# A change to a kernel

A Trainium2 kernel in raw Bass. Each change is traced through the code before it is run; then its result is given, and at the end why.

## The inputs

From the reference program:

~~~python
kernel_name = 'mk_perceiver_d2_seqx_r4_64f019'
~~~

The reference program's inputs, by name, type and shape:

~~~text
x: float32 [16, 64, 256]
ctx_1024: float32 [16, 256, 256]
mask_BxS2_ik0: int32 [16, 256]
L0_xattn_ln_l_w: float32 [256]
L0_xattn_ln_l_b: float32 [256]
L0_xattn_ln_c_w: float32 [256]
L0_xattn_ln_c_b: float32 [256]
L0_xattn_Wq: float32 [256, 1024]
L0_xattn_Wkv: float32 [256, 2048]
L0_xattn_Wo: float32 [1024, 256]
L0_xattn_bo: float32 [256]
L0_attn_wq: float32 [256, 64]
L0_attn_bq: float32 [64]
L0_attn_wqc: float32 [64, 128]
L0_attn_bqc: float32 [128]
L0_attn_wqr: float32 [256, 128]
L0_attn_bqr: float32 [128]
L0_attn_wkv: float32 [256, 64]
L0_attn_bkv: float32 [64]
L0_attn_wkr: float32 [256, 128]
L0_attn_bkr: float32 [128]
L0_attn_wkc: float32 [64, 128]
L0_attn_bkc: float32 [128]
L0_attn_wv: float32 [64, 256]
L0_attn_bv: float32 [256]
L0_attn_wo: float32 [256, 256]
L0_attn_bo: float32 [256]
L0_ffn_ln1_g: float32 [256]
L0_ffn_ln1_b: float32 [256]
L0_ffn_ln2_g: float32 [256]
L0_ffn_ln2_b: float32 [256]
L0_ffn_Wq: float32 [256, 256]
L0_ffn_Wk: float32 [256, 256]
L0_ffn_Wv: float32 [256, 256]
L0_ffn_Wo: float32 [256, 256]
L0_ffn_Wg: float32 [256, 8]
L0_ffn_W1: float32 [8, 256, 1024]
L0_ffn_b1: float32 [8, 1024]
L0_ffn_W2: float32 [8, 1024, 256]
L0_ffn_b2: float32 [8, 256]
L1_xattn_Wq: float32 [256, 256]
L1_xattn_bq: float32 [256]
L1_xattn_Wk: float32 [256, 256]
L1_xattn_bk: float32 [256]
L1_xattn_Wv: float32 [256, 256]
L1_xattn_bv: float32 [256]
L1_xattn_Wo: float32 [256, 256]
L1_xattn_bo: float32 [256]
L1_attn_W_Q: float32 [256, 256]
L1_attn_W_K: float32 [256, 256]
L1_attn_W_V: float32 [256, 256]
L1_attn_W_O: float32 [256, 256]
L1_ffn_k0: bool [512, 1024]
L1_ffn_k1: bool [1024, 1024]
L1_ffn_k2: bool [1024, 256]
L1_ffn_s0: float32 []
L1_ffn_s1: float32 []
L1_ffn_s2: float32 []
~~~

## The kernel

This version passes the check below. Parts that the changes do not touch are left out, as marked.

~~~python
from contextlib import ExitStack
import numpy as np
import concourse.bass as bass
from concourse import mybir
F32 = mybir.dt.float32
F32R = mybir.dt.float32r
BF16 = mybir.dt.bfloat16
U8 = mybir.dt.uint8
U32 = mybir.dt.uint32
I32 = mybir.dt.int32
ALU = mybir.AluOpType
ACT = mybir.ActivationFunctionType
AX_X = mybir.AxisListType.X
P = 128
B, N, D, S = 16, 64, 256, 256
T = B * N // P
KD = D // P
H = 16
INNER = 1024
E, F = 8, 1024
FT = F // P
# ... lines 22 to 25 left out
COLS = {}
# ... lines 27 to 31 left out
def build(nc, a, out, upto=9):
    with ExitStack() as ctx:
        at = [(nc.sbuf_base + 31) // 32 * 32]
        def sb(name, shape, dt=F32):
            size = int(np.prod(shape[1:])) * (1 if dt == U8 else 2 if dt == BF16 else 4)
            here = at[0]
            at[0] += (size + 31) // 32 * 32
            assert at[0] <= nc.sbuf_usable_end, (name, at[0])
            return nc.alloc_sbuf_tensor_at(name, shape, dt, offset=here)
        def sem(name):
            return ctx.enter_context(nc.semaphore(name))
        ps = ctx.enter_context(nc.psum_tensor("ps", [P, 8, 512], F32))
# ... lines 44 to 61 left out
        ln_ve = sb("ln_ve", [P, 5])
# ... lines 63 to 68 stand in the diff
        mark = at[0]
# ... lines 70 to 73 left out
            g["lat"] = sb(tag + "lat", [P, D])
# ... lines 75 to 84 left out
            g["rinv"] = sb(tag + "rinv", [P, 2, 4])
            g["nmax"] = sb(tag + "nmax", [P, 2, 4])
            return g
        X0 = cross_buffers("x0", 8, INNER)
# ... lines 89 to 94 left out
        hT = sb("hT", [P, KD, P])
        qT = sb("qT", [P, KD, P])
        kTs = sb("kTs", [P, KD, P])
        cqkvT = sb("cqkvT", [P, P])
# ... lines 99 to 103 left out
        vbd = [sb(f"vbd{i}", [P, 2, 8, 2, 16]) for i in range(2)]
# ... lines 105 to 109 left out
        ffw0 = sb("ffw0", [P, KD, F], F32R)
        ffw1 = sb("ffw1", [P, FT, F], F32R)
        ffw2 = sb("ffw2", [P, FT, D], F32R)
        ffraw = sb("ffraw", [P, 2, 2, F], U8)
# ... lines 114 to 133 left out
        X1 = cross_buffers("x1", KD, D, h1_at)
# ... lines 135 to 142 left out
        ld = {k: sem("ld_" + k) for k in ("x", "const", "x0w", "mla", "sq0", "sq1", "xw", "pad", "wg", "b2")}
# ... lines 144 to 146 left out
        setup = sem("setup")
# ... lines 148 to 154 stand in the diff
            with e.Fori(0, T // 2 - 1) as i:
                for s in range(2):
# ... lines 157 to 162 stand in the diff
                last = nc.vector.bn_stats(ln_st[:, i, :], src)
            last.then_inc(ln_stats, 1)
            dve.wait_ge(ln_stats, idx + 1)
            dve.sem_inc(dve_go, 1)
            for i in range(len(srcs)):
                last = nc.vector.bn_aggr(ln_mv[:, i, :], ln_st[:, i, :])
            last.then_inc(ln_aggr, 1)
        def ln_rstd_pool(pool, k, idx):
            pool.wait_ge(ln_aggr, idx + 1)
            nc.gpsimd.tensor_tensor(ln_ve[:, 0:k], ln_mv[:, 0:k, 1], eps[:, 0:k], ALU.add).then_inc(ln_eps, 1)
            pool.wait_ge(ln_eps, idx + 1)
            nc.gpsimd.tensor_tensor(ln_rs[:, 0:k], ln_ve[:, 0:k], neghalf[:, 0:k], ALU.pow).then_inc(ln_rstd, 1)
        def ln_apply(dve, srcs, dsts, idx):
            dve.wait_ge(ln_rstd, idx + 1)
# ... lines 177 to 182 stand in the diff
                fill_done0 = sem(f"x{l}_fill_done0")
# ... lines 184 to 201 left out
                y_done = sem(f"x{l}_y_done")
# ... lines 203 to 209 stand in the diff
            c.first = {k: c.fills.index(k) for k in ("cT", "lat", "k", "v", "q")}
            c.kg = 8 if l == 0 else KD
            c.fill_done, c.fill_free = (c.fill_done0, c.fill_done1), (c.fill_free0, c.fill_free1)
# ... lines 213 to 220 stand in the diff
                kind, i, bank, m = c.fills[j], j - c.first[c.fills[j]], j % 2, c.per * t + j // 2
# ... lines 222 to 231 stand in the diff
                    for tok in range(4):
                        last = nc.tensor.transpose(dst[:, tok * P:tok * P + P], src[:, tok, i * P:i * P + P], ident)
                elif kind == "lat":
                    last = nc.tensor.transpose(dst[:, 0:P], g["lat"][:, i * P:i * P + P], ident)
# ... lines 236 to 278 left out
            def pad2(t, b):
                one = padneg[:, bass.ds(2 * t + b, 1), :]
# ... lines 281 to 290 left out
            def values(t, s, un):
# ... lines 292 to 297 left out
                for j in range(4):
                    p = 4 * hf + j
                    for kt in range(2):
                        if l == 0:
                            dst, w = ps[:, XV, j * P:j * P + P], g["v"][s][:, 2 * b + kt, p * P:p * P + P]
                        else:
                            dst, w = ps[32 * j:32 * j + 32, XV, 0:P], g["v"][s][:, 2 * b + kt, p * 32:p * 32 + 32]
                        last = nc.tensor.matmul(dst, w, g["pT"][un % 2][:, 2 * j + kt, :], start=(kt == 0), stop=(kt == 1))
                last.then_inc(c.pv_done, 1)
            def project(t):
                pe.wait_ge(c.y_free, t + 1)
                pe.wait_ge(c.pv_free, 4 * t + 5)
                for k in range(c.kg):
                    last = nc.tensor.matmul(ps[:, XY, 0:D], g["attT"][:, k, :], g["wo"][:, k, :], start=(k == 0), stop=(k == c.kg - 1))
                last.then_inc(c.y_done, 1)
# ... lines 313 to 318 left out
            def step(t, s, nxt):
# ... lines 320 to 331 left out
        def evacuate(eng, c, t, s, j):
            g, l = c.g, c.l
            kind, i, bank, m = c.fills[j], j - c.first[c.fills[j]], j % 2, c.per * t + j // 2
            src = ps[:, XF[bank], :]
# ... lines 336 to 365 left out
        def act_cross(act, c):
            g, l = c.g, c.l
            def exps(t, un):
                n, slot = 4 * t + un, un % 2
                act.wait_ge(c.clip_done, n + 1)
                for j in range(4):
# ... lines 372 to 374 left out
                    else:
                        if j == 0:
                            act.wait_ge(c.p_free, n + 1)
                        last = nc.scalar.activation(g["p"][slot][:, j, :], ps[:, XS + j // 2, (j % 2) * S:(j % 2) * S + S], ACT.Exp,
                                                    bias=g["nmax"][:, slot, j:j + 1], scale=0.25, accum_out=g["sum"][:, slot, j:j + 1])
# ... lines 380 to 391 left out
            def step(t, s, nxt):
# ... lines 393 to 403 left out
                    move_pT(t, un)
# ... lines 405 to 411 stand in the diff
                    srcs = [g["cin"][:, s, k, :] for k in range(4)] + [xt]
# ... lines 413 to 429 stand in the diff
                        for bank in range(2):
                            dve.wait_ge(c.fill_free[bank], c.per * t + c.first["k"] // 2 + 1)
# ... lines 432 to 458 left out
            def pick(t, un):
# ... lines 460 to 467 left out
                else:
                    nc.vector.tensor_scalar(g["pv0"][:, :], ps[:, XV, 0:N], par_of[:, 0:1], vec("xbv", hf), ALU.mult, ALU.add).then_inc(c.pv0_done, 1)
# ... lines 470 to 481 stand in the diff
                for s in range(2):
# ... lines 483 to 496 left out
            def step(t, s, nxt, more):
                for un in range(4):
# ... lines 499 to 514 left out
                    if more and un < 3:
                        if un == 1:
# ... lines 517 to 536 stand in the diff
                nc.gpsimd.tensor_tensor(g["p"][slot][:, :, :], g["p"][slot][:, :, :],
                                        g["rinv"][:, slot, :].rearrange("p (j o) -> p j o", o=1).broadcast_to((P, 4, S)),
                                        ALU.mult).then_inc(c.norm_done, 1)
# ... lines 540 to 544 left out
            with pool.Fori(0, T // 2 - 1) as i:
                for s in range(2):
                    t = 2 * i + s
                    scale_p(t, 1)
                    norm(t + 2, 0)
                    scale_p(t, 2)
# ... lines 551 to 560 stand in the diff
            lat_ps = sem("sa_lat_ps")
            lat = sem("sa_lat")
# ... lines 563 to 565 left out
            rope = sem("sa_rope")
# ... lines 567 to 573 stand in the diff
            max = sem("sa_max")
# ... lines 575 to 577 left out
            rinv = sem("sa_rinv")
            norm = sem("sa_norm")
# ... lines 580 to 584 left out
            y_free = sem("sa_y_free")
# ... lines 586 to 602 stand in the diff
                    last.then_inc(SA.lat_ps, 1)
# ... lines 604 to 608 left out
                    pe.wait_ge(SA.lat, g + 1)
# ... lines 610 to 634 stand in the diff
                pe.wait_ge(SA.kbd, g + 1)
# ... lines 636 to 643 left out
            def probs_T(t):
                g = g0 + t
                pe.wait_ge(SA.norm, g + 1)
                for j in range(8):
                    last = nc.tensor.transpose(ps[:, 5 + j // 4, (j % 4) * P:(j % 4) * P + P],
                                               pr[:, 2 * j:2 * j + 2, :].rearrange("p h n -> p (h n)"), ident)
                last.then_inc(SA.pT_ps, 1)
            def values(t, s):
                g = g0 + t
                pe.wait_ge(SA.pT, g + 1)
                pe.wait_ge(SA.vbd, g + 2)
                pe.wait_ge(SA.y_free, g + 1)
                for j in range(8):
                    for b in range(2):
                        last = nc.tensor.matmul(ps[32 * (j % 4):32 * (j % 4) + 32, 7, (j // 4) * P + 64 * b:(j // 4) * P + 64 * b + 64],
                                                vbd[s][:, b, j, :, :].rearrange("p a d -> p (a d)"), prT[:, j, 64 * b:64 * b + 64],
                                                start=True, stop=True, skip_group_check=True)
                last.then_inc(SA.att_ps, 1)
# ... lines 662 to 667 left out
                last.then_inc(SA.y_ps, 1)
# ... lines 669 to 687 stand in the diff
                act.wait_ge(SA.hT_ps, g0 + t + 1)
                if L == 1:
                    for k in range(KD):
                        last = nc.scalar.activation(hT[:, k, :], ps[:, 0, k * P:k * P + P], ACT.Identity, bias=vec("ln1_b", k), scale=vec("ln1_g", k))
# ... lines 692 to 710 stand in the diff
                nc.scalar.activation(pr[:, :, :], pr[:, :, :], ACT.Exp, scale=0.25).then_inc(SA.exp, 1)
            def probs_T(t):
                act.wait_ge(SA.pT_ps, g0 + t + 1)
# ... lines 714 to 746 stand in the diff
                cos, sin = cst[:, C_COS:C_COS + P], cst[:, C_SIN:C_SIN + P]
                for i, (bias, tab) in enumerate((("bqr", cos), ("bqs", sin), ("bkr", cos), ("bks", sin))):
                    last = nc.vector.scalar_tensor_tensor(rope[:, i, :], ps[:, 2, i * P:i * P + P], vec(bias), tab, ALU.add, ALU.mult)
                last.then_inc(SA.roped0, 1)
                dve.wait_ge(SA.roped0, g + 1)
# ... lines 752 to 759 stand in the diff
                last.then_inc(SA.vbd, 1)
            def spread_k(t):
# ... lines 762 to 768 stand in the diff
                        last = nc.vector.tensor_tensor(kbd[:, hf, b, :, :], src.rearrange("p (o n) -> p o n", o=1).broadcast_to((P, 8, N)),
                                                       head_of.rearrange("p (h o) -> p h o", o=1).broadcast_to((P, 8, N)), ALU.mult)
                last.then_inc(SA.kbd, 1)
            def softmax_a(t):
                g = g0 + t
                sc = ps[:, 3:5, :].rearrange("p a (h n) -> p (a h) n", n=N)
                dve.wait_ge(SA.s_ps, g + 1)
                nc.vector.tensor_reduce(smax[:, :], sc, AX_X, ALU.max).then_inc(SA.max, 1)
                dve.wait_ge(SA.max, g + 1)
                nc.vector.tensor_tensor(pr[:, :, :], sc, smax[:, :].rearrange("p (h o) -> p h o", o=1).broadcast_to((P, H, N)),
                                        ALU.subtract).then_inc(SA.sub, 1)
            def softmax_b(t):
                g = g0 + t
                dve.wait_ge(SA.exp, g + 1)
                nc.vector.tensor_reduce(ssum[:, :], pr[:, :, :], AX_X, ALU.add).then_inc(SA.sum, 1)
                dve.wait_ge(SA.sum, g + 1)
                nc.vector.reciprocal(srinv[:, :], ssum[:, :]).then_inc(SA.rinv, 1)
            def attention(t):
                dve.wait_ge(SA.att_ps, g0 + t + 1)
                if L == 0:
                    for k in range(KD):
                        last = nc.vector.tensor_scalar(sattT[:, k, :], ps[:, 7, k * P:k * P + P], vec("bv0", k), None, ALU.add)
# ... lines 791 to 797 stand in the diff
                dve.wait_ge(SA.y_ps, g + 1)
                first = ut if L == 1 else xt
                nc.vector.tensor_tensor(first, ps[:, 7, 256:512], first, ALU.add).then_inc(SA.y_free, 1)
                dve.wait_ge(SA.y_free, g + 2)
                if L == 0:
                    nc.vector.tensor_tensor(xt, xt, rows[:, 1, :], ALU.add).then_inc(SA.x_done, 1)
                elif L == 1:
# ... lines 805 to 867 stand in the diff
            router_ps = sem("mo_router_ps")
# ... lines 869 to 881 left out
            w1_free = sem("mo_w1_free")
# ... lines 883 to 891 stand in the diff
                last.then_inc(MO.mT_ps, 1)
            tiles(pe, lambda t, s, nxt: rows_T(t, s))
# ... lines 894 to 929 left out
            def step(e, s, nxt):
                hidden(e, s, 1)
                outputs(e, s, 0)
                if nxt:
                    hidden(e + 1, 1 - s, 0)
                outputs(e, s, 1)
            tiles(pe, step)
        def act_moe(act):
            act.sem_inc(MO.mT, 2)
            act.sem_inc(MO.w1_free, 4)
            def rows_T(t, s, nxt):
                act.wait_ge(MO.mT_ps, t + 1)
                act.sem_inc(act_go, 1)
                for k in range(KD):
                    last = nc.scalar.activation(mT[:, k, bass.ds(t * P, P)], ps[:, s, k * P:k * P + P], ACT.Identity,
                                                bias=vec("ln2_b", k), scale=vec("ln2_g", k))
                last.then_inc(MO.mT, 1)
# ... lines 947 to 954 left out
            def hidden(e, s, c):
                for f in range(FT):
                    act.wait_ge(MO.w1_ps, 16 * e + 8 * c + f + 1)
                    act.sem_inc(act_go, 1)
                    nc.scalar.activation(h1[c][:, f, :], ps[:, f % 4, :], ACT.Gelu_apprx_tanh,
                                         bias=col[:, bass.ds(e * FT + (COLS["b1"][0] + f), 1)]).then_inc(MO.w1_free, 1)
            def step(e, s, nxt):
                for c in range(2):
# ... lines 963 to 973 stand in the diff
                if nxt:
# ... lines 975 to 1016 left out
            dve.sem_inc(MO.w2_free, 4)
            def step(e, s, nxt):
                for c in range(2):
                    for i in range(4):
                        n = 8 * e + 4 * c + i
                        dve.wait_ge(MO.w2_ps, n + 1)
# ... lines 1023 to 1033 stand in the diff
            xT_hi = sem("ff_xT_hi")
# ... lines 1035 to 1042 left out
        PIECES = [("w0", 0), ("w0", 1), ("w1", 0), ("w1", 1), ("w1", 2), ("w1", 3), ("w2", 0)]
        def pool_ff_weights(pool):
            for n, (w, i) in enumerate(PIECES):
# ... lines 1046 to 1049 left out
                if w == "w1":
                    last = nc.gpsimd.tensor_scalar(ffw1[:, 2 * i:2 * i + 2, :], raw[:, :, :], 2.0, -1.0, ALU.mult, ALU.add)
# ... lines 1052 to 1071 stand in the diff
                    last.then_inc(FF.xT_ps, 1)
# ... lines 1073 to 1092 left out
        def act_ff(act):
            act.sem_inc(FF.r_free, 4)
            act.wait_ge(FF.scale, 2)
            with act.Fori(0, 2) as c:
# ... lines 1097 to 1099 left out
                for layer in range(2):
                    for f in range(FT):
                        n = 16 * c + 8 * layer + f
                        act.wait_ge(FF.r_ps, n + 1)
# ... lines 1104 to 1110 stand in the diff
                dve.sem_inc(k, v)
            dve.wait_ge(SA.y_free, 3 * T + 1)
# ... lines 1113 to 1122 stand in the diff
                for layer, dst in enumerate((f0, f1)):
                    for f in range(FT):
                        n = 16 * c + 8 * layer + f
                        dve.wait_ge(FF.r_free, n + 5)
                        nc.vector.tensor_copy(dst[0][:, f, :], fh[f % 2][:, :]).then_inc(FF.hi, 1)
                        dve.wait_ge(FF.hi, n + 1)
                        nc.vector.tensor_tensor(dst[1][:, f, :], fh[f % 2][:, :], dst[0][:, f, :].bitcast(F32), ALU.subtract).then_inc(FF.split, 1)
                        dve.wait_ge(FF.split, n + 1)
                        dve.sem_inc(FF.h_free, 1)
                for i in range(4):
# ... lines 1133 to 1140 stand in the diff
                sp.dma_start(dst, src).then_inc(s, 16)
            def weight(name):
                return a[name].rearrange("(k p) n -> p k n", p=P)
            def ctx_tile(l, t, s):
                sp.dma_start((X0, X1)[l]["cin"][:, s, :, :], y_at[bass.ds(t, 1), :, :, :].rearrange("o p k d -> p (o k) d")).then_inc(ld_ctx[l][s], 16)
            def expert(e, s):
                sp.dma_start(ew1[s][:, :, :], a["L0_ffn_W1"][bass.ds(e, 1), :, :].rearrange("o (k p) n -> p (o k) n", p=P)).then_inc(ld_e[s], 16)
                sp.dma_start(ew2[s][:, :, :], a["L0_ffn_W2"][bass.ds(e, 1), :, :].rearrange("o (k p) n -> p (o k) n", p=P)).then_inc(ld_e[s], 16)
# ... lines 1149 to 1161 left out
            sp.wait_ge(pool_setup, 4)
# ... lines 1163 to 1168 left out
            for i, w in enumerate("QKVO"):
# ... lines 1170 to 1176 stand in the diff
            sp.wait_ge(pool_setup, 6)
            whole(b2[0:E, :], a["L0_ffn_b2"], ld["b2"])
            for i, w in enumerate(("Wq", "Wk", "Wv", "Wo")):
                whole(xw[:, :, i, :], weight("L1_xattn_" + w), ld["xw"])
# ... lines 1181 to 1187 stand in the diff
                elif w == "w1":
                    whole(ffraw[:, n % 2, :, :], weight("L1_ffn_k1")[:, 2 * i:2 * i + 2, :], ld_ff[n % 2])
                else:
                    whole(ffraw[:, n % 2, :, :].rearrange("p a n -> p (a n)").rearrange("p (k d) -> p k d", d=D), weight("L1_ffn_k2"), ld_ff[n % 2])
            if upto >= 2:
                with sp.Fori(0, E // 2 - 1) as i:
                    for s in range(2):
                        sp.wait_ge(MO.w2_ps, 8 * (2 * i + s) + 8)
# ... lines 1196 to 1206 left out
            if upto >= 5:
                for c in range(2):
                    sp.wait_ge(FF.y_free, 4 * c + 6)
                    sp.dma_start(out_v[:, 4 * c:4 * c + 4, :], x[:, 4 * c:4 * c + 4, :]).then_inc(stored, 16)
            else:
                s_, v_ = [(X[0].x_done, T), (SA.x_done, T), (MO.w2_free, 8 * E + 4), (X[1].x_done, T), (SA.y_free, 3 * T + 1)][upto]
                sp.wait_ge(s_, v_)
                sp.dma_start(out_v[:, 0:4, :], x[:, 0:4, :]).then_inc(stored, 16)
                sp.dma_start(out_v[:, 4:8, :], x[:, 4:8, :]).then_inc(stored, 16)
            if upto < 5:
                for k, v in (("b2", 16), ("xw", 64), ("wg", 16), ("sq0", 64), ("sq1", 64), ("mla", 160)):
                    sp.wait_ge(ld[k], v)
# ... lines 1219 to 1226 stand in the diff
            nc.gpsimd.memset(eps[:, :], EPS).then_inc(pool_setup, 1)
# ... lines 1228 to 1232 left out
            pool.wait_ge(X[0].x_done, T)
            nc.gpsimd.memset(b2[:, :], 0.0).then_inc(pool_setup, 1)
            pool.wait_ge(ld["pad"], 16)
            nc.gpsimd.tensor_scalar(padneg[0:1, :, :], maskrow[0:1, :, :], 0.0, NEG, ALU.is_equal, ALU.mult).then_inc(pool_setup, 1)
            nc.gpsimd.memset(gate[:, :, :], 0.0).then_inc(pool_setup, 1)
            if upto >= 1:
# ... lines 1239 to 1252 stand in the diff
            act_cross(act, X[0])
# ... lines 1254 to 1344 left out
~~~

## The check

Each version is built for the chip and then run in the instruction-level simulator with its race detector on. The run must end, and the outputs must be finite and agree with the reference within bounds. A version can fail by a data race, a semaphore race, a deadlock, NaN or inf, wrong values, a read of memory that it has not written, or a refusal by the build. The simulator fills memory that was never written with NaN and refuses most reads of bytes that still belong to an earlier tile.

## Change 1, to the kernel above

~~~diff
--- before.py
+++ after.py
@@ -63,6 +63,12 @@
         ln_rs = sb("ln_rs", [P, 5])
         neghalf = sb("neghalf", [P, 5])
         eps = sb("eps", [P, 5])
+        rn_st = sb("rn_st", [P, 6])
+        rn_cur = sb("rn_cur", [P, 2, 2])
+        rn_tmp = sb("rn_tmp", [P, 2, 4])
+        rn_mean = sb("rn_mean", [P, T])
+        rn_rs = sb("rn_rs", [P, T])
+        rn_rs2 = sb("rn_rs2", [P, T])
         def vec(name, i=0):
             at0, _ = COLS[name]
             return col[:, at0 + i:at0 + i + 1]
@@ -148,7 +154,8 @@
         pool_setup = sem("pool_setup")
         ln_stats, ln_aggr, ln_eps, ln_rstd = (sem(k) for k in ("ln_stats", "ln_aggr", "ln_eps", "ln_rstd"))
         ln_done = sem("ln_done")
-        dve_go, act_go = sem("dve_go"), sem("act_go")
+        dve_go, act_go, pool_go = sem("dve_go"), sem("act_go"), sem("pool_go")
+        rn_stats, rn_aggr, rn_eps, rn_twice, rn_rstd, rn_done = (sem(k) for k in ("rn_stats", "rn_aggr", "rn_eps", "rn_twice", "rn_rstd", "rn_done"))
         stored = sem("stored")
         block = ctx.enter_context(nc.Block())
         def tiles(e, step):
@@ -157,6 +164,12 @@
                     step(2 * i + s, s, True)
             step(T - 2, 0, True)
             step(T - 1, 1, False)
+        def tiles2(e, step):
+            with e.Fori(0, T // 2 - 1) as i:
+                for s in range(2):
+                    step(2 * i + s, s, True, True)
+            step(T - 2, 0, True, False)
+            step(T - 1, 1, False, False)
         def ln_statistics(dve, srcs, idx):
             dve.sem_inc(dve_go, 1)
             for i, src in enumerate(srcs):
@@ -177,6 +190,39 @@
             for i, (src, dst) in enumerate(zip(srcs, dsts)):
                 last = nc.vector.tensor_scalar(dst, src, ln_mv[:, i, 0:1], ln_rs[:, i:i + 1], ALU.subtract, ALU.mult)
             last.then_inc(ln_done, 1)
+        ROW_BASE = {k: i * T for i, k in enumerate(("mla", "ffn", "moe", "x1", "attn", "mlp"))}
+        def row_statistics(dve, src, s, idx):
+            dve.wait_ge(rn_rstd, idx + 1)
+            dve.sem_inc(dve_go, 1)
+            nc.vector.bn_stats(rn_st[:, :], src).then_inc(rn_stats, 1)
+            dve.wait_ge(rn_stats, idx + 1)
+            dve.sem_inc(dve_go, 1)
+            nc.vector.bn_aggr(rn_cur[:, s, :], rn_st[:, :]).then_inc(rn_aggr, 1)
+        def row_rstd(pool, t, s, phase):
+            idx = ROW_BASE[phase] + t
+            var, one, tmp = rn_cur[:, s, 1:2], bass.ds(t, 1), rn_tmp[:, s, :]
+            pool.wait_ge(rn_aggr, idx + 1)
+            nc.gpsimd.tensor_tensor(tmp[:, 0:1], var, eps[:, 0:1], ALU.add).then_inc(rn_eps, 1)
+            nc.gpsimd.tensor_copy(rn_mean[:, one], rn_cur[:, s, 0:1])
+            pool.wait_ge(rn_eps, idx + 1)
+            if phase != "ffn":
+                pool.sem_inc(pool_go, 1)
+                nc.gpsimd.tensor_tensor(rn_rs[:, one], tmp[:, 0:1], neghalf[:, 0:1], ALU.pow).then_inc(rn_rstd, 1)
+                return
+            rs, v2, rs2 = tmp[:, 1:2], tmp[:, 2:3], tmp[:, 3:4]
+            for i, (dst, p, q, op) in enumerate(((rs, tmp[:, 0:1], neghalf[:, 0:1], ALU.pow), (v2, var, rs, ALU.mult), (v2, v2, rs, ALU.mult),
+                                                 (v2, v2, eps[:, 0:1], ALU.add), (rs2, v2, neghalf[:, 0:1], ALU.pow))):
+                nc.gpsimd.tensor_tensor(dst, p, q, op).then_inc(rn_twice, 1)
+                pool.wait_ge(rn_twice, 5 * t + i + 1)
+            pool.sem_inc(pool_go, 1)
+            nc.gpsimd.tensor_copy(rn_rs[:, one], rs)
+            nc.gpsimd.tensor_tensor(rn_rs2[:, one], rs2, rs, ALU.mult).then_inc(rn_rstd, 1)
+        def row_apply(dve, t, src, dsts, phase):
+            idx, one = ROW_BASE[phase] + t, bass.ds(t, 1)
+            dve.wait_ge(rn_rstd, idx + 3)
+            for dst, rs in zip(dsts, (rn_rs, rn_rs2)):
+                last = nc.vector.tensor_scalar(dst, src, rn_mean[:, one], rs[:, one], ALU.subtract, ALU.mult)
+            last.then_inc(rn_done, 1)
         XS, XF, XT, XV, XY = 0, (2, 3), (4, 5), 6, 7
         def cross(l):
             class c:
@@ -203,7 +249,7 @@
                 y_free = sem(f"x{l}_y_free")
                 x_done = sem(f"x{l}_x_done")
                 q_spread = sem(f"x{l}_q_spread")
-            c.l, c.g = l, (X0, X1)[l]
+            c.l, c.g, c.next = l, (X0, X1)[l], ("mla", "attn")[l]
             c.fills = ["cT"] * 2 + ["lat"] * 2 + ["q"] * 2 + (["k"] * 8 + ["v"] * 8 if l == 0 else ["k"] * 2 + ["v"] * 2)
             c.groups = ((0, 8), (8, 12), (12, 16), (16, 22)) if l == 0 else ((0, 6), (6, 7), (7, 8), (8, 10))
             c.per = len(c.fills) // 2
@@ -213,8 +259,6 @@
             c.pT_done, c.pT_free = (c.pT_done0, c.pT_done1), (c.pT_free0, c.pT_free1)
             return c
         X = [cross(0), cross(1)]
-        LN_BASE = {"x0": 0, "mla": 2 * T, "ffn": 3 * T, "moe": 5 * T, "x1": 6 * T, "attn": 7 * T, "mlp": 8 * T}
-        LN_COUNT = 9 * T
         def pe_cross(pe, c):
             g, l = c.g, c.l
             def fill(t, s, j):
@@ -222,10 +266,10 @@
                 dst = ps[:, XF[bank], :]
                 if j == 0:
                     if l == 0:
-                        pe.wait_ge(ln_done, LN_BASE["x0"] + 2 * t + 2)
+                        pe.wait_ge(ln_done, 2 * t + 2)
                     else:
                         pe.wait_ge(ld_ctx[1][s], 8 * (t - s) + 16)
-                        pe.wait_ge(ln_done, LN_BASE["x1"] + t + 1)
+                        pe.wait_ge(rn_done, ROW_BASE["x1"] + t + 1)
                 pe.wait_ge(c.fill_free[bank], m + 1)
                 if kind == "cT":
                     src = g["cn"] if l == 0 else g["cin"][:, s]
@@ -405,7 +449,6 @@
             tiles(act, step)
         def dve_cross(dve, c):
             g, l = c.g, c.l
-            base = LN_BASE["x0" if l == 0 else "x1"]
             def norm(t, s, part):
                 xt = x[:, bass.ds(t, 1), :].rearrange("p a d -> p (a d)")
                 if l == 0:
@@ -413,17 +456,15 @@
                     dsts = [g["cn"][:, k, :] for k in range(4)] + [g["lat"][:, :]]
                     if part == 0:
                         dve.wait_ge(ld_ctx[0][s], 8 * (t - s) + 16)
-                        ln_statistics(dve, srcs, base + 2 * t)
+                        ln_statistics(dve, srcs, 2 * t)
                     elif part == 1:
-                        ln_apply(dve, srcs, dsts, base + 2 * t)
-                        dve.wait_ge(ln_done, base + 2 * t + 1)
-                        ln_statistics(dve, [g["lat"][:, :]], base + 2 * t + 1)
+                        ln_apply(dve, srcs, dsts, 2 * t)
+                        dve.wait_ge(ln_done, 2 * t + 1)
+                        ln_statistics(dve, [g["lat"][:, :]], 2 * t + 1)
                     else:
-                        ln_apply(dve, [g["lat"][:, :]], [g["lat"][:, :]], base + 2 * t + 1)
-                elif part == 0:
-                    ln_statistics(dve, [xt], base + t)
+                        ln_apply(dve, [g["lat"][:, :]], [g["lat"][:, :]], 2 * t + 1)
                 elif part == 1:
-                    ln_apply(dve, [xt], [g["lat"][:, :]], base + t)
+                    row_apply(dve, t, xt, [g["lat"][:, :]], "x1")
             def spread_q(t, s):
                 for i in range(KD):
                     if i == 0:
@@ -470,12 +511,16 @@
                     dve.wait_ge(c.pv0_done, n + 1)
                     last = nc.vector.scalar_tensor_tensor(g["attT"][:, hf, cols], ps[:, XV, N:2 * N], par_of[:, 1:2], g["pv0"][:, :], ALU.mult, ALU.add)
                 last.then_inc(c.pv_free, 1)
-            def residual(t):
+            def residual(t, s):
                 xt = x[:, bass.ds(t, 1), :].rearrange("p a d -> p (a d)")
                 dve.wait_ge(c.y_done, t + 1)
                 nc.vector.tensor_tensor(xt, ps[:, XY, 0:D], xt, ALU.add).then_inc(c.y_free, 1)
                 dve.wait_ge(c.y_free, t + 2)
                 nc.vector.tensor_tensor(xt, xt, rows[:, 0 if l == 0 else 2, :], ALU.add).then_inc(c.x_done, 1)
+                dve.wait_ge(c.x_done, t + 1)
+                row_statistics(dve, xt, s, ROW_BASE[c.next] + t)
+            if l == 0:
+                dve.sem_inc(rn_rstd, 2)
             for k, v in ((c.fill_free[1], 1), (c.s_free, 1), (c.pT_free[1], 1), (c.pv_free, 1), (c.y_free, 1), (c.p_free, 2)):
                 dve.sem_inc(k, v)
             if l == 0:
@@ -517,20 +562,13 @@
                             dve.wait_ge(c.fill_done[0], c.per * (t + 1) + 2)
                             dve.wait_ge(c.fill_done[1], c.per * (t + 1) + 2)
                         norm(t + 2, s, un)
-                residual(t)
-            with dve.Fori(0, T // 2 - 1) as i:
-                for s in range(2):
-                    step(2 * i + s, s, True, True)
-            step(T - 2, 0, True, False)
-            step(T - 1, 1, False, False)
+                residual(t, s)
+            tiles2(dve, step)
         def pool_cross(pool, c):
             g, l = c.g, c.l
-            base = LN_BASE["x0" if l == 0 else "x1"]
             def norm(t, part):
                 if l == 0:
-                    ln_rstd_pool(pool, (5, 1)[part], base + 2 * t + part)
-                elif part == 0:
-                    ln_rstd_pool(pool, 1, base + t)
+                    ln_rstd_pool(pool, (5, 1)[part], 2 * t + part)
             def scale_p(t, un):
                 n, slot = 4 * t + un, un % 2
                 pool.wait_ge(c.rinv_done, n + 1)
@@ -551,10 +589,14 @@
                     norm(t + 2, 1)
                     scale_p(t, 3)
                     scale_p(t + 1, 0)
+                    row_rstd(pool, t, s, c.next)
             for un in range(1, 8):
                 scale_p(T - 2 + un // 4, un % 4)
+                if un == 4:
+                    row_rstd(pool, T - 2, 0, c.next)
+            row_rstd(pool, T - 1, 1, c.next)
         y_at = ctx_views(a["ctx_1024"])
-        LAYERS = ("mla", "ffn", "attn")
+        LAYERS, NEXT = ("mla", "ffn", "attn"), ("ffn", "moe", "mlp")
         class SA:
             hT_ps = sem("sa_hT_ps")
             hT = sem("sa_hT")
@@ -567,7 +609,8 @@
             qk_ps = sem("sa_qk_ps")
             q_ps = sem("sa_q_ps")
             q = sem("sa_q")
-            kv_ps = sem("sa_kv_ps")
+            k_ps = sem("sa_k_ps")
+            v_ps = sem("sa_v_ps")
             kbd = sem("sa_kbd")
             vbd = sem("sa_vbd")
             s_ps = sem("sa_s_ps")
@@ -586,17 +629,17 @@
             x_done = sem("sa_x_done")
         def pe_self(pe, L):
             sq = w_sq[0 if L == 1 else 1]
-            per = 2 if L == 1 else 1
-            base, g0 = LN_BASE[LAYERS[L]], T * L
+            g0, v_bank = T * L, 1 if L == 0 else 2
             def rows_T(t):
-                pe.wait_ge(ln_done, base + per * t + per)
+                pe.wait_ge(rn_done, ROW_BASE[LAYERS[L]] + t + 1)
+                if not isinstance(t, int) or t > 0:
+                    pe.wait_ge(SA.q, g0 + t)
                 for k in range(KD):
                     last = nc.tensor.transpose(ps[:, 0, k * P:k * P + P], h[:, k * P:k * P + P], ident)
                 last.then_inc(SA.hT_ps, 1)
-            def project(t, s):
+            def project_qk(t):
                 g = g0 + t
                 pe.wait_ge(SA.hT, g + 1)
-                pe.wait_ge(SA.vbd, g + 1)
                 if L == 0:
                     for k in range(KD):
                         last = nc.tensor.matmul(ps[:, 0, 256:384], w_mla[:, k, 0:P], hT[:, k, :], start=(k == 0), stop=(k == 1))
@@ -610,25 +653,25 @@
                     nc.tensor.matmul(ps[:, 0, 384:512], w_mlac[:, 0:P], cqkvT[:, :], start=True, stop=True)
                     nc.tensor.matmul(ps[:, 0, 0:P], w_mlac[:, P:2 * P], cqkvT[:, :], start=True, stop=True).then_inc(SA.q_ps, 1)
                 else:
-                    for i in range(KD):
-                        for k in range(KD):
-                            last = nc.tensor.matmul(ps[:, 0, 256 + i * P:384 + i * P], sq[:, k, 0, i * P:i * P + P], hT[:, k, :],
-                                                    start=(k == 0), stop=(k == 1))
-                    last.then_inc(SA.q_ps, 1)
-                    for i in range(KD):
-                        for k in range(KD):
-                            nc.tensor.matmul(ps[:, 1, i * P:i * P + P], sq[:, k, 1, i * P:i * P + P], hT[:, k, :],
-                                             start=(k == 0), stop=(k == 1))
+                    for bank, at0, w, done in ((1, 0, 1, SA.k_ps), (0, 256, 0, SA.q_ps)):
+                        for i in range(KD):
+                            for k in range(KD):
+                                last = nc.tensor.matmul(ps[:, bank, at0 + i * P:at0 + i * P + P], sq[:, k, w, i * P:i * P + P], hT[:, k, :],
+                                                        start=(k == 0), stop=(k == 1))
+                        last.then_inc(done, 1)
+            def project_v(t):
+                g = g0 + t
+                pe.wait_ge(SA.vbd, g + 1)
                 ks = 1 if L == 0 else KD
                 for b in range(2):
                     for k in range(ks):
                         for par in range(2):
                             w = w_mlac[:, 2 * P:2 * P + D] if L == 0 else sq[:, k, 2, :]
                             v_in = cqkvT[:, 64 * b:64 * b + 64] if L == 0 else hT[:, k, 64 * b:64 * b + 64]
-                            last = nc.tensor.matmul(ps[64 * par:64 * par + 64, 1, 256 + P * b:256 + P * b + P], v_in,
+                            last = nc.tensor.matmul(ps[64 * par:64 * par + 64, v_bank, 256 + P * b:256 + P * b + P], v_in,
                                                     w.rearrange("p (j a d) -> p a j d", a=2, d=16)[:, par, :, :],
                                                     start=(k == 0), stop=(k == ks - 1), skip_group_check=True)
-                last.then_inc(SA.kv_ps, 1)
+                last.then_inc(SA.v_ps, 1)
             def scores(t):
                 g = g0 + t
                 pe.wait_ge(SA.q, g + 1)
@@ -669,19 +712,25 @@
             pe.wait_ge(ld["mla"] if L == 0 else ld["sq0"] if L == 1 else ld["sq1"], 160 if L == 0 else 64)
             pe.wait_ge(setup, 5)
             rows_T(0)
-            project(0, 0)
+            project_qk(0)
+            project_v(0)
+            rows_T(1)
             scores(0)
-            def step(t, s, nxt):
-                if nxt:
-                    rows_T(t + 1)
+            project_qk(1)
+            project_v(1)
+            def step(t, s, nxt, more):
                 probs_T(t)
-                if nxt:
-                    project(t + 1, 1 - s)
-                values(t, s)
+                if more:
+                    rows_T(t + 2)
                 if nxt:
                     scores(t + 1)
+                if more:
+                    project_qk(t + 2)
+                values(t, s)
+                if more:
+                    project_v(t + 2)
                 output(t)
-            tiles(pe, step)
+            tiles2(pe, step)
         def act_self(act, L):
             g0 = T * L
             def rows_T(t):
@@ -692,19 +741,19 @@
                 else:
                     last = nc.scalar.activation(hT[:, :, :], ps[:, 0, 0:256], ACT.Copy)
                 last.then_inc(SA.hT, 1)
+            def latent(t):
+                act.wait_ge(SA.lat_ps, g0 + t + 1)
+                nc.scalar.activation(cqkvT[:, :], ps[:, 0, 256:384], ACT.Gelu, bias=vec("bqkv")).then_inc(SA.lat, 1)
             def project(t):
                 g = g0 + t
+                act.wait_ge(SA.q_ps, g + 1)
                 if L == 0:
-                    act.wait_ge(SA.lat_ps, g + 1)
-                    nc.scalar.activation(cqkvT[:, :], ps[:, 0, 256:384], ACT.Gelu, bias=vec("bqkv")).then_inc(SA.lat, 1)
-                    act.wait_ge(SA.q_ps, g + 1)
                     nc.scalar.activation(qT[:, 0, :], ps[:, 0, 384:512], ACT.Gelu, bias=vec("bqc"))
                     nc.scalar.activation(kTs[:, 0, :], ps[:, 0, 0:P], ACT.Gelu, bias=vec("bkc"))
                     act.wait_ge(SA.rope, g + 1)
                     nc.scalar.activation(qT[:, 1, :], rope[:, 0, :], ACT.Gelu)
                     nc.scalar.activation(kTs[:, 1, :], rope[:, 2, :], ACT.Gelu).then_inc(SA.q, 1)
                 else:
-                    act.wait_ge(SA.q_ps, g + 1)
                     nc.scalar.activation(qT[:, :, :], ps[:, 0, 256:512], ACT.Copy).then_inc(SA.q, 1)
             def exps(t):
                 act.wait_ge(SA.sub, g0 + t + 1)
@@ -714,33 +763,34 @@
                 for i in range(2):
                     last = nc.scalar.activation(prT[:, 4 * i:4 * i + 4, :], ps[:, 5 + i, :], ACT.Copy)
                 last.then_inc(SA.pT, 1)
-            rows_T(0)
-            project(0)
-            exps(0)
-            def step(t, s, nxt):
+            for t in range(2):
+                rows_T(t)
+                if L == 0:
+                    latent(t)
+                project(t)
+                if t == 0:
+                    exps(t)
+            def step(t, s, nxt, more):
+                probs_T(t)
+                if more:
+                    rows_T(t + 2)
+                    if L == 0:
+                        latent(t + 2)
+                    else:
+                        project(t + 2)
                 if nxt:
-                    rows_T(t + 1)
-                probs_T(t)
-                if nxt:
-                    project(t + 1)
                     exps(t + 1)
-            tiles(act, step)
+                if more and L == 0:
+                    project(t + 2)
+            tiles2(act, step)
         def dve_self(dve, L, x_sem, x_val):
-            per = 2 if L == 1 else 1
-            base, g0 = LN_BASE[LAYERS[L]], T * L
-            def norm_a(t):
-                xt = x[:, bass.ds(t, 1), :].rearrange("p a d -> p (a d)")
-                ln_statistics(dve, [xt], base + per * t)
-            def norm_b(t):
+            g0 = T * L
+            def norm(t):
                 xt = x[:, bass.ds(t, 1), :].rearrange("p a d -> p (a d)")
                 ut = u[:, bass.ds(t, 1), :].rearrange("p a d -> p (a d)")
                 if not isinstance(t, int) or g0 + t > 0:
                     dve.wait_ge(SA.hT_ps, g0 + t)
-                ln_apply(dve, [xt], [ut if L == 1 else h[:, :]], base + per * t)
-                if L == 1:
-                    dve.wait_ge(ln_done, base + per * t + 1)
-                    ln_statistics(dve, [ut], base + per * t + 1)
-                    ln_apply(dve, [ut], [h[:, :]], base + per * t + 1)
+                row_apply(dve, t, xt, [ut, h[:, :]] if L == 1 else [h[:, :]], LAYERS[L])
             def rotate(t):
                 g = g0 + t
                 dve.wait_ge(SA.rope_ps, g + 1)
@@ -752,8 +802,8 @@
                 nc.vector.tensor_tensor(rope[:, 0, :], rope[:, 0, :], rope[:, 1, :], ALU.add)
                 nc.vector.tensor_tensor(rope[:, 2, :], rope[:, 2, :], rope[:, 3, :], ALU.add).then_inc(SA.rope, 1)
             def spread_v(t, s):
-                dve.wait_ge(SA.kv_ps, g0 + t + 1)
-                v = ps[:, 1, 256:512].rearrange("p (b j d) -> p b j d", b=2, j=8)
+                dve.wait_ge(SA.v_ps, g0 + t + 1)
+                v = ps[:, 1 if L == 0 else 2, 256:512].rearrange("p (b j d) -> p b j d", b=2, j=8)
                 for par in range(2):
                     r = slice(64 * par, 64 * par + 64)
                     last = nc.vector.tensor_copy(vbd[s][r, :, :, par, :], v[r, :, :, :])
@@ -762,7 +812,7 @@
                 if L == 0:
                     dve.wait_ge(SA.q, g0 + t + 1)
                 else:
-                    dve.wait_ge(SA.kv_ps, g0 + t + 1)
+                    dve.wait_ge(SA.k_ps, g0 - T + t + 1)
                 for hf in range(KD):
                     for b in range(2):
                         src = kTs[:, hf, 64 * b:64 * b + 64] if L == 0 else ps[:, 1, hf * P + 64 * b:hf * P + 64 * b + 64]
@@ -791,7 +841,7 @@
                 else:
                     last = nc.vector.tensor_copy(sattT[:, :, :], ps[:, 7, 0:256])
                 last.then_inc(SA.att, 1)
-            def residual(t):
+            def residual(t, s):
                 g = g0 + t
                 xt = x[:, bass.ds(t, 1), :].rearrange("p a d -> p (a d)")
                 ut = u[:, bass.ds(t, 1), :].rearrange("p a d -> p (a d)")
@@ -805,63 +855,55 @@
                     nc.vector.tensor_tensor(xt, xt, ut, ALU.add).then_inc(SA.x_done, 1)
                 else:
                     dve.sem_inc(SA.x_done, 1)
+                if L == 0:
+                    dve.wait_ge(SA.x_done, g + 1)
+                row_statistics(dve, ut if L == 1 else xt, s, ROW_BASE[NEXT[L]] + t)
             dve.wait_ge(x_sem, x_val)
             if L == 0:
                 dve.sem_inc(SA.vbd, 1)
                 dve.sem_inc(SA.y_free, 1)
                 for s in range(2):
                     nc.vector.memset(vbd[s][:, :, :, :, :], 0.0).then_inc(setup, 1)
-            def prepare(t, s):
+            for t in range(2):
+                norm(t)
+                if t == 1:
+                    softmax_a(0)
                 if L == 0:
                     rotate(t)
-                    spread_v(t, s)
-                    spread_k(t)
-                else:
-                    spread_k(t)
-                    spread_v(t, s)
-            norm_a(0)
-            norm_b(0)
-            prepare(0, 0)
-            softmax_a(0)
-            norm_a(1)
-            norm_b(1)
-            softmax_b(0)
+                spread_k(t)
+                if t == 1:
+                    softmax_b(0)
+                spread_v(t, t)
             def step(t, s, nxt, more):
                 if more:
-                    norm_a(t + 2)
-                if nxt:
-                    prepare(t + 1, 1 - s)
-                attention(t)
+                    norm(t + 2)
                 if nxt:
                     softmax_a(t + 1)
                 if more:
-                    norm_b(t + 2)
-                residual(t)
+                    if L == 0:
+                        rotate(t + 2)
+                    else:
+                        spread_k(t + 2)
                 if nxt:
                     softmax_b(t + 1)
-            with dve.Fori(0, T // 2 - 1) as i:
-                for s in range(2):
-                    step(2 * i + s, s, True, True)
-            step(T - 2, 0, True, False)
-            step(T - 1, 1, False, False)
+                attention(t)
+                if more:
+                    spread_v(t + 2, s)
+                    if L == 0:
+                        spread_k(t + 2)
+                residual(t, s)
+            tiles2(dve, step)
         def pool_self(pool, L):
-            per = 2 if L == 1 else 1
-            base, g0 = LN_BASE[LAYERS[L]], T * L
-            def norm(t):
-                for i in range(per):
-                    ln_rstd_pool(pool, 1, base + per * t + i)
             def scale_p(t):
-                pool.wait_ge(SA.rinv, g0 + t + 1)
+                pool.wait_ge(SA.rinv, T * L + t + 1)
                 nc.gpsimd.tensor_tensor(pr[:, :, :], pr[:, :, :], srinv[:, :].rearrange("p (h o) -> p h o", o=1).broadcast_to((P, H, N)),
                                         ALU.mult).then_inc(SA.norm, 1)
-            norm(0)
-            norm(1)
+            def step(t, s, nxt):
+                if nxt:
+                    scale_p(t + 1)
+                row_rstd(pool, t, s, NEXT[L])
             scale_p(0)
-            with pool.Fori(0, T // 2 - 1) as i:
-                for s in range(2):
-                    norm(2 * i + s + 2)
-                    scale_p(2 * i + s + 1)
-            scale_p(T - 1)
+            tiles(pool, step)
         class MO:
             mT_ps = sem("mo_mT_ps")
             mT = sem("mo_mT")
@@ -883,9 +925,8 @@
             w2_ps = sem("mo_w2_ps")
             w2_free = sem("mo_w2_free")
         def pe_moe(pe):
-            base = LN_BASE["moe"]
             def rows_T(t, s):
-                pe.wait_ge(ln_done, base + t + 1)
+                pe.wait_ge(rn_done, ROW_BASE["moe"] + t + 1)
                 pe.wait_ge(MO.mT, t + 1)
                 for k in range(KD):
                     last = nc.tensor.transpose(ps[:, s, k * P:k * P + P], h[:, k * P:k * P + P], ident)
@@ -963,11 +1004,8 @@
                     hidden(e, s, c)
             tiles(act, step)
         def dve_moe(dve):
-            base = LN_BASE["moe"]
             def norm(t):
-                ut = u[:, bass.ds(t, 1), :].rearrange("p a d -> p (a d)")
-                ln_statistics(dve, [ut], base + t)
-                ln_apply(dve, [ut], [h[:, :]], base + t)
+                row_apply(dve, t, u[:, bass.ds(t, 1), :].rearrange("p a d -> p (a d)"), [h[:, :]], "moe")
             dve.wait_ge(SA.x_done, 2 * T)
             norm(0)
             def step_norm(t, s, nxt):
@@ -1023,11 +1061,14 @@
                         dve.wait_ge(MO.w2_free, n + 1)
                         nc.vector.scalar_tensor_tensor(x[:, 4 * c + i, :], ps[:, 4 + i, 0:D], gate[:, 4 * c + i, bass.ds(e, 1)], x[:, 4 * c + i, :],
                                                        ALU.mult, ALU.add).then_inc(MO.w2_free, 1)
+                        if not nxt:
+                            dve.wait_ge(MO.w2_free, n + 5)
+                            row_statistics(dve, x[:, 4 * c + i, :], i % 2, ROW_BASE["x1"] + 4 * c + i)
             tiles(dve, step)
         def pool_moe(pool):
-            tiles(pool, lambda t, s, nxt: ln_rstd_pool(pool, 1, LN_BASE["moe"] + t))
+            tiles(pool, lambda t, s, nxt: row_rstd(pool, t, s, "x1"))
         class FF:
-            raw_free = sem("ff_raw_free")
+            w0 = sem("ff_w0")
             w = sem("ff_w")
             scale = sem("ff_scale")
             xT_ps = sem("ff_xT_ps")
@@ -1052,20 +1093,16 @@
                 else:
                     last = nc.gpsimd.tensor_scalar(ffw2[:, :, :], raw.rearrange("p a n -> p (a n)").rearrange("p (k d) -> p k d", d=D), 2.0, -1.0, ALU.mult, ALU.add)
                 last.then_inc(FF.w, 1)
-                pool.wait_ge(FF.w, n + 1)
-                pool.sem_inc(FF.raw_free, 1)
         def dve_ff_weights(dve):
-            dve.sem_inc(FF.raw_free, 2)
             for n in range(KD):
                 dve.wait_ge(ld_ff[n], 32)
-                nc.vector.tensor_tensor(ffw0[:, n, :], ffraw[:, n, 0, :], ffraw[:, n, 1, :], ALU.subtract).then_inc(FF.w, 1)
-                dve.wait_ge(FF.w, n + 1)
-                dve.sem_inc(FF.raw_free, 1)
+                nc.vector.tensor_tensor(ffw0[:, n, :], ffraw[:, n, 0, :], ffraw[:, n, 1, :], ALU.subtract).then_inc(FF.w0, 1)
         def pe_ff(pe):
-            pe.wait_ge(FF.w, len(PIECES))
+            pe.wait_ge(FF.w0, KD)
+            pe.wait_ge(FF.w, len(PIECES) - KD)
             with pe.Fori(0, 2) as c:
                 for i in range(4):
-                    pe.wait_ge(ln_done, LN_BASE["mlp"] + 4 * c + i + 1)
+                    pe.wait_ge(rn_done, ROW_BASE["mlp"] + 4 * c + i + 1)
                     pe.wait_ge(FF.xT, 4 * c + i + 1)
                     for k in range(KD):
                         last = nc.tensor.transpose(ps[:, i % 2, k * P:k * P + P], h[:, k * P:k * P + P], ident)
@@ -1104,7 +1141,6 @@
                         act.wait_ge(FF.h_free, n + 1)
                         nc.scalar.activation(fh[f % 2][:, :], ps[:, 2 + f % 4, :], ACT.Relu, scale=ffs[:, layer:layer + 1]).then_inc(FF.r_free, 1)
         def dve_ff(dve):
-            base = LN_BASE["mlp"]
             nc.vector.tensor_scalar(ffs[:, 0:1], vec("s0"), 4.0, None, ALU.mult).then_inc(FF.scale, 1)
             nc.vector.tensor_scalar(ffs[:, 1:2], vec("s1"), 2.0, None, ALU.mult).then_inc(FF.scale, 1)
             for k, v in ((FF.xT, 2), (FF.h_free, 2), (FF.y_free, 2)):
@@ -1113,10 +1149,9 @@
             with dve.Fori(0, 2) as c:
                 for i in range(4):
                     xt = x[:, bass.ds(4 * c + i, 1), :].rearrange("p a d -> p (a d)")
-                    ln_statistics(dve, [xt], base + 4 * c + i)
                     if i > 0:
                         dve.wait_ge(FF.xT_ps, 4 * c + i)
-                    ln_apply(dve, [xt], [h[:, :]], base + 4 * c + i)
+                    row_apply(dve, 4 * c + i, xt, [h[:, :]], "mlp")
                     dve.wait_ge(FF.xT_hi, 4 * c + i + 1)
                     nc.vector.tensor_tensor(fxT[1][:, :, i * P:i * P + P], ps[:, i % 2, 0:D].rearrange("p (k n) -> p k n", k=2),
                                             fxT[0][:, :, i * P:i * P + P].bitcast(F32), ALU.subtract).then_inc(FF.xT, 1)
@@ -1133,8 +1168,6 @@
                     xt = x[:, bass.ds(4 * c + i, 1), :].rearrange("p a d -> p (a d)")
                     dve.wait_ge(FF.y_ps, 4 * c + i + 1)
                     nc.vector.scalar_tensor_tensor(xt, ps[:, 6 + i % 2, 0:D], vec("s2"), xt, ALU.mult, ALU.add).then_inc(FF.y_free, 1)
-        def pool_ff(pool):
-            tiles(pool, lambda t, s, nxt: ln_rstd_pool(pool, 1, LN_BASE["mlp"] + t))
         @block.sync
         def _(sp):
             def whole(dst, src, s):
@@ -1170,7 +1203,7 @@
                 whole(w_sq[1][:, :, i, :], weight("L1_attn_W_" + w), ld["sq1"])
             with sp.Fori(0, T // 2 - 1) as i:
                 for s in range(2):
-                    sp.wait_ge(ln_done, LN_BASE["x0"] + 2 * (2 * i + s) + 2)
+                    sp.wait_ge(ln_done, 2 * (2 * i + s) + 2)
                     ctx_tile(0, 2 * i + s + 2, s)
             sp.wait_ge(X[0].x_done, T)
             whole(maskrow[0:1, :, :], a["mask_BxS2_ik0"].rearrange("(o b) s -> o b s", o=1), ld["pad"])
@@ -1181,7 +1214,8 @@
             for e in range(2):
                 expert(e, e)
             for n, (w, i) in enumerate(PIECES):
-                sp.wait_ge(FF.raw_free, n + 1)
+                if n >= 2:
+                    sp.wait_ge(FF.w0 if n < 4 else FF.w, n - 1 if n < 4 else n - 3)
                 if w == "w0":
                     for half in range(2):
                         whole(ffraw[:, n % 2, half, :], a["L1_ffn_k0"][half * D + i * P:half * D + i * P + P, :], ld_ff[n % 2])
@@ -1219,8 +1253,10 @@
                 for i in range(2):
                     sp.wait_ge(ld_e[i], 32)
             sp.wait_ge(stored, 32)
-            sp.wait_ge(dve_go, 2 * LN_COUNT)
-            sp.wait_ge(act_go, T + 2 * E * FT)
+            if upto >= 5:
+                sp.wait_ge(dve_go, 2 * (2 * T + len(ROW_BASE) * T))
+                sp.wait_ge(pool_go, len(ROW_BASE) * T)
+                sp.wait_ge(act_go, T + 2 * E * FT)
         @block.gpsimd
         def _(pool):
             nc.gpsimd.memset(neghalf[:, :], -0.5).then_inc(pool_setup, 1)
@@ -1239,14 +1275,13 @@
                 pool_self(pool, 0)
             if upto >= 2:
                 pool_self(pool, 1)
+            pool_ff_weights(pool)
+            if upto >= 2:
                 pool_moe(pool)
-            pool_ff_weights(pool)
             if upto >= 3:
                 pool_cross(pool, X[1])
             if upto >= 4:
                 pool_self(pool, 2)
-            if upto >= 5:
-                pool_ff(pool)
         @block.scalar
         def _(act):
             act.wait_ge(ld["const"], 48)
~~~

### Trace

1. Diff in order.
- Six small `rn_*` tiles.
- Semaphores `pool_go` and `rn_*`; helper `tiles2`.
- `row_statistics` (DVE), `row_rstd` (Pool), `row_apply` (DVE), indexed by `ROW_BASE`.
- Cross: x1 uses stored statistics; `residual` adds statistics for the next phase; Pool adds `row_rstd`.
- Self attention: `kv_ps` splits into `k_ps` and `v_ps`; v goes to bank 2 for L>=1; PE, ACT, DVE and Pool are re-pipelined two rows ahead.
- MoE: statistics of x after the last expert.
- FF: `raw_free` goes, `FF.w0` comes; Pool converts weights before `pool_moe`.
- SP tail counts change.

2. Space and names. The tiles take 32+32+32+32+32+32 = 192 bytes per partition, before `mark`, so outside the overlaid region. The limit cannot be formed from printed lines; the growth is small.

3. Counts of `rn_rstd`. `dve.sem_inc(rn_rstd, 2)` comes first, then one increment per row. Statistics row idx wait for idx+1, meaning rows up to idx-2 are done. Apply waits for idx+3, meaning rows 0..idx are done. Row 0: waits 1 then 3. Row 20: 21 and 23. Row 47: 48 and 50 = 2+48. Phases are produced in the order mla, ffn, moe, x1, attn, mlp, matching 0, 8, ..., 40.

4. Could `rn_cur[:, s]` be overwritten while Pool reads it? Row idx reuses the slot of idx-2, whose readers precede its `rn_rstd` increment. The parity holds across phases, since T = 8 and MoE uses `i % 2`. `rn_tmp` follows the same chain through `rn_aggr`.

5. Is single `rn_st` safe against the previous row's `bn_aggr`? Before each `bn_stats`, DVE waits on a later DVE result: `c.x_done, t + 1`, `SA.x_done, g + 1`, `SA.y_free, g + 2` or `MO.w2_free, n + 5`. The Trainium skill calls the VectorE queue strict FIFO, so that completion covers the older `bn_aggr`. The same waits make the summed row visible to `bn_stats`.

6. Are columns of `rn_mean` and `rn_rs` overwritten early? Column t for ffn is written after `rn_aggr` of ffn row t, sent by DVE after `norm(t)` of mla used it. x1 columns come after all MoE norms; attn column t comes after x1's apply of t. `rn_rs2` is written for ffn only and read for L == 1 only. The unsignalled Pool copy of the mean precedes the signalling pow; each core runs its shares in order and completion needs all eight, so the copy is finished.

7. Double normalisation. v2 = var*rs*rs + eps, rs2 = v2^-0.5, stored product rs2*rs. The first result has mean zero, so h = (x-mean)*rs*rs2 is the second layernorm. `rn_twice` for t=0 waits 1..5, t=3 16..20, t=7 36..40; every dependent Pool step is waited for.

8. Cross Pool order. Step t does `scale_p(t + 1, 0)` and then `row_rstd(t)`, which waits for DVE's `residual(t)` at the end of step t. Everything that step needs from Pool comes earlier. Tail: un=4 is unit (T-1,0), then row T-2; row T-1 last. No cycle.

9. Self PE, trip t: probs(t), rows(t+2), scores(t+1), qk(t+2), values(t), v(t+2), output(t). Bank 0: rows(t+2) waits `SA.q, g0 + t'`, so row t+1 is evacuated. For L=0 that `SA.q` follows `SA.rope`, so DVE has left bank 2 and ACT has read `rope`. This replaces the moved `SA.vbd` wait.

10. Banks 1 and 2, L>=1. k(t+2) is written after scores(t+1) waited `SA.kbd`, hence after `spread_k(t+1)`. v(t+2) waits `SA.vbd, g + 1`, which with the seed 1 is `spread_v(t+1)`. At the change from L=0, `values(T-1)` waited `SA.vbd` g+2, so bank 1 is free before the unguarded first k write. Banks 3 and 4 are covered by norm(t), 5 and 6 by the `SA.pT` wait of values(t-1), 7 by `y_free`.

11. SBUF reuse. `hT` and `cqkvT` are rewritten only after `hT_ps`/`lat_ps` of the new row, behind v(t+1) on PE. `qT`, `kTs`, `kbd`: q_ps(t+2) and k_ps(t+2) follow scores(t+1). `pr`: s_ps(t+1) follows probs(t). `vbd[s]`: v_ps(t+2) follows values(t). `prT`: pT_ps(t) follows values(t-1). `h`: norm(t+2) waits hT_ps of row t+1. Matmuls complete in program order by the Trainium skill's TensorE page, so these increments cover older reads.

12. Prologue. ACT: rows0, latent0, project0, exps0, rows1. exps0 needs `softmax_a(0)`, behind norm(1) and s_ps(0). PE's rows(1) needs norm(1) and q(0), both available, then scores(0). spread_k(1) needs q or k of row 1, which needs ACT rows1 after exps0; DVE already issued `softmax_a(0)`. It closes.

13. Steady loop. L=0 ACT runs exps(t+1) before project(t+2); DVE runs softmax_a(t+1), rotate(t+2), softmax_b(t+1), attention(t), spread_v, spread_k. PE reaches values(t) needing only lat(t+2), pT(t), vbd(t), y_free of t-1. For L>=1 ACT's project(t+2) needs PE only, while DVE's spread_k(t+2) follows softmax_a(t+1). At T-2 and T-1 the guards drop the absent rows. `k_ps` waits g0-T+t+1: 1..8, then 9..16. No cycle.

14. MoE. Only e=7 takes `not nxt`; after the add `w2_free` is 4+n+1 = n+5. Pool runs `row_rstd` for x1 in order, so DVE's wait for two rows back ends.

15. FF weights. SP: n=2,3 wait `w0` 1,2; n=4,5,6 wait `w` 1,2,3, freeing pieces 2,3,4 in the same slots. PE waits 2 and 5, total 7. Could Pool's earlier conversion starve x1 statistics? SP loads all pieces before experts 2 and up, so the old kernel already needed the DVE piece conversion before later expert work. The new order needs nothing from `pool_moe`. Placement of the DVE call is left out; no cycle shows.

16. Tail counts. `dve_go`: 2 per call, 16+48 calls = 128 = 2*(16+48). `pool_go`: 48. Operands are SBUF on Pool and [P,1] fp32 scalars on DVE.

17. Weighing. The riskiest new access is PE's reuse of bank 0 and bank 2 two rows ahead without the old `SA.vbd` wait; the `SA.q` wait in `rows_T` closes it, with `SA.kbd` in `scores` for bank 1. Residual doubt lies in left-out lines. The forecast is a pass.

Verdict before the run: it passes the check (chance of passing: 83 in 100).

### Result

The version passed the check.

## Why change 1 passed

A near version deadlocked:

~~~text
DeadlockException: Deadlock detected!
simulate(): machine quiescent with 6 timeline(s) still parked — deadlock:
  Core 0: PL waits for DVE, DVE waits for PE, PE waits for SP, SP waits for PL.
  The program has branches, so an instruction said to be still to come may never run.
  Core 0: PL is stuck at I-708 (TensorTensor, kernel.py:205): rn_aggr (Sem129) is 24 and must be >= 25. DVE I-3532 (BNStatsAggregate, kernel.py:200) would add 1, but comes 38 instructions after I-3456, where DVE is stuck; 15 more instructions would add to it.
[cut]
~~~

From that version to this one:

~~~diff
--- before.py
+++ after.py
@@ -1276,6 +1276,7 @@
             if upto >= 2:
                 pool_self(pool, 1)
+            pool_ff_weights(pool)
+            if upto >= 2:
                 pool_moe(pool)
-            pool_ff_weights(pool)
             if upto >= 3:
                 pool_cross(pool, X[1])
~~~

The easiest place to break was Pool's order. `pool_moe` now runs `row_rstd(pool, t, s, "x1")`, and its first wait needs `row_statistics` from DVE's `if not nxt:` branch, so the last expert. That expert's weights come from SP. SP first walks `PIECES`, and from n = 4 it waits on `FF.w` (n - 3 = 1, 2, 3), which only Pool's `pool_ff_weights` raises. In this version `pool_ff_weights(pool)` comes before `pool_moe(pool)`, so SP gets its counts and goes on to the remaining experts.

The near version has those two calls swapped, and nothing else differs. Its message fits. Pool has `rn_aggr` at 24 and needs 25, which is `ROW_BASE["x1"]` = 24 plus row 0 plus 1. DVE waits for PE, PE for SP and SP for Pool. The SP wait is likely `FF.w` at 1 for n = 4; the message as cut does not name it.

The old kernel could keep `pool_moe` first because it only did `ln_rstd_pool` for the moe rows, which DVE produces before the expert loop. The rule comes from the code: Pool executes its stream in order, and a wait placed before the instruction that releases its own producers never ends.

On a chip. No chip run of this version is shown, and a pass in the simulator leaves that open.

The trace in hindsight. The forecast was right. Step 15 comes nearest: its `w` counts 1, 2, 3 and "needs nothing from `pool_moe`" hold on recount. But it asks only whether early conversion starves the statistics. It never states that the opposite order deadlocks, and it names only "the DVE piece conversion" where the old `raw_free` counts 5, 6, 7 needed Pool too.

Step 13 is false in "needing only lat(t+2), pT(t), vbd(t), y_free": before `values(t)` PE also passes `SA.norm`, `rn_done`, `SA.q`, `SA.kbd` and `SA.hT`, and `SA.lat` only for L = 0.

Step 1 is loose in listing Pool among the engines re-pipelined two rows ahead: `pool_self` now runs `scale_p(t + 1)` and then `row_rstd` for row t, and its old `norm` two rows ahead is gone.

Steps 8, 13 and 15 rested partly on left-out lines; the pass settles their deadlock doubts in the simulator. Step 17 ranks the PSUM bank reuse riskiest and passes over the Pool order.

To carry over. When a change gives an engine's phase a new wait on results from a later stage, follow that stage's inputs back through the loader, and check that every count the same engine owes the loader before it loads those inputs is issued before the new wait.
